# Rescheduling of an attention block kernel: projection unit order, early score tiles, value products, and the split of the output projection into heads and tails

A Trainium2 kernel in raw Bass, reviewed for correctness before it was run.

## The reference

~~~python
import numpy as np
import jax
import jax.numpy as jnp
def _softmax(x, axis=-1):
    return jax.nn.softmax(x, axis=axis)
def _gelu(x):
    return jax.nn.gelu(x, approximate=True)
def _silu(x):
    return jax.nn.silu(x)
def _sigmoid(x):
    return jax.nn.sigmoid(x)
def _layernorm(x, axis=-1, eps=1e-05):
    m = jnp.mean(x, axis=axis, keepdims=True)
    v = jnp.var(x, axis=axis, keepdims=True)
    return (x - m) / jnp.sqrt(v + eps)
def _scatter_add(tgt, idx, src, axis=0):
    return tgt.at[idx].add(src)
def _segment_sum(src, seg, n):
    return jax.ops.segment_sum(src, seg, n)
kernel_name = 'mk_seq_postln_d1_jaxref_r8_743b20'
def setup_inputs(seed: int=0):
    np.random.seed(seed)
    _w = jnp.asarray
    def _L0_attn_setup():
        import jax, jax.numpy as jnp
        import numpy as np
        B, S, D = (2, 128, 512)
        H, KVH, HD = (32, 8, 128)
        GROUPS = H // KVH
        LAT, LH = (128, 32)
        THETA = 10000.0
        SCALE = 1.0 / float(np.sqrt(HD))
        def _rope_cos_sin(seq_len, head_dim, theta):
            inv_freq = 1.0 / theta ** (jnp.arange(0, head_dim, 2, dtype=jnp.float32) / head_dim)
            t = jnp.arange(seq_len, dtype=jnp.float32)
            freqs = jnp.outer(t, inv_freq)
            emb = jnp.concatenate([freqs, freqs], axis=-1)
            return (jnp.cos(emb), jnp.sin(emb))
        def _rotate_half(x):
            h = x.shape[-1] // 2
            return jnp.concatenate([-x[..., h:], x[..., :h]], axis=-1)
        def _apply_rope(x, cos, sin):
            return x * cos[None, None] + _rotate_half(x) * sin[None, None]
        def _causal_attn(q, k, v, scale):
            s = jnp.einsum('bhqd,bhkd->bhqk', q, k) * scale
            mask = jnp.tril(jnp.ones((q.shape[2], k.shape[2]), dtype=bool))
            s = jnp.where(mask[None, None], s, jnp.finfo(s.dtype).min)
            p = jax.nn.softmax(s, axis=-1)
            return jnp.einsum('bhqk,bhkd->bhqd', p, v)
        key = jax.random.key(seed)
        ks = jax.random.split(key, 9)
        sd = 0.02
        mk = lambda k, shape: jax.random.normal(k, shape, dtype=jnp.float32) * sd
        return {'hidden_states': jax.random.normal(ks[0], (B, S, D), dtype=jnp.float32), 'w_q': mk(ks[1], (D, H * HD)), 'w_k': mk(ks[2], (D, KVH * HD)), 'w_v': mk(ks[3], (D, KVH * HD)), 'w_o': mk(ks[4], (H * HD, D)), 'w_lq': mk(ks[5], (D, LAT)), 'w_lk': mk(ks[6], (LAT, LH * HD)), 'w_lv': mk(ks[7], (D, LH * HD)), 'w_lo': mk(ks[8], (LH * HD, D))}
    _L0_attn_in = _L0_attn_setup()
    def _L0_ffn_setup():
        import jax, jax.numpy as jnp
        import numpy as np
        R = 16
        LORA_ALPHA = 16
        SCALING = LORA_ALPHA / R
        key = jax.random.key(seed)
        kx, kr, ka = jax.random.split(key, 3)
        B, S, D, DO, E = (4, 256, 512, 512, 8)
        x = jax.random.normal(kx, (B, S, D), dtype=jnp.float32)
        bound_r = 1.0 / np.sqrt(D)
        route_w = jax.random.uniform(kr, (E, D), jnp.float32, -bound_r, bound_r)
        bound_a = 1.0 / np.sqrt(D)
        A = jax.random.uniform(ka, (E, R, D), jnp.float32, -bound_a, bound_a)
        kb = jax.random.fold_in(key, 7)
        Bw = jax.random.normal(kb, (E, DO, R), dtype=jnp.float32) * 0.02
        return {'x': x, 'route_w': route_w, 'A': A, 'Bw': Bw}
    _L0_ffn_in = _L0_ffn_setup()
    _d = {'L0_attn_hidden_states': _L0_attn_in['hidden_states'], 'L0_attn_w_q': _L0_attn_in['w_q'], 'L0_attn_w_k': _L0_attn_in['w_k'], 'L0_attn_w_v': _L0_attn_in['w_v'], 'L0_attn_w_o': _L0_attn_in['w_o'], 'L0_attn_w_lq': _L0_attn_in['w_lq'], 'L0_attn_w_lk': _L0_attn_in['w_lk'], 'L0_attn_w_lv': _L0_attn_in['w_lv'], 'L0_attn_w_lo': _L0_attn_in['w_lo'], 'L0_ffn_route_w': _L0_ffn_in['route_w'], 'L0_ffn_A': _L0_ffn_in['A'], 'L0_ffn_Bw': _L0_ffn_in['Bw']}
    _x0 = _d['L0_attn_hidden_states']
    _d['L0_attn_hidden_states'] = jax.random.normal(jax.random.fold_in(jax.random.key(seed), 1), (1, 1024, 512), dtype=_x0.dtype)
    del _x0
    return _d
def reference(L0_attn_hidden_states, L0_attn_w_q, L0_attn_w_k, L0_attn_w_v, L0_attn_w_o, L0_attn_w_lq, L0_attn_w_lk, L0_attn_w_lv, L0_attn_w_lo, L0_ffn_route_w, L0_ffn_A, L0_ffn_Bw):
    def _L0_attn_ref(hidden_states, w_q, w_k, w_v, w_o, w_lq, w_lk, w_lv, w_lo):
        import jax, jax.numpy as jnp
        import numpy as np
        B, S, D = (2, 128, 512)
        H, KVH, HD = (32, 8, 128)
        GROUPS = H // KVH
        LAT, LH = (128, 32)
        THETA = 10000.0
        SCALE = 1.0 / float(np.sqrt(HD))
        def _rope_cos_sin(seq_len, head_dim, theta):
            inv_freq = 1.0 / theta ** (jnp.arange(0, head_dim, 2, dtype=jnp.float32) / head_dim)
            t = jnp.arange(seq_len, dtype=jnp.float32)
            freqs = jnp.outer(t, inv_freq)
            emb = jnp.concatenate([freqs, freqs], axis=-1)
            return (jnp.cos(emb), jnp.sin(emb))
        def _rotate_half(x):
            h = x.shape[-1] // 2
            return jnp.concatenate([-x[..., h:], x[..., :h]], axis=-1)
        def _apply_rope(x, cos, sin):
            return x * cos[None, None] + _rotate_half(x) * sin[None, None]
        def _causal_attn(q, k, v, scale):
            s = jnp.einsum('bhqd,bhkd->bhqk', q, k) * scale
            mask = jnp.tril(jnp.ones((q.shape[2], k.shape[2]), dtype=bool))
            s = jnp.where(mask[None, None], s, jnp.finfo(s.dtype).min)
            p = jax.nn.softmax(s, axis=-1)
            return jnp.einsum('bhqk,bhkd->bhqd', p, v)
        x = hidden_states
        bsz, q_len, _ = x.shape
        q = (x @ w_q).reshape(bsz, q_len, H, HD).transpose(0, 2, 1, 3)
        k = (x @ w_k).reshape(bsz, q_len, KVH, HD).transpose(0, 2, 1, 3)
        v = (x @ w_v).reshape(bsz, q_len, KVH, HD).transpose(0, 2, 1, 3)
        lq = x @ w_lq
        lk = (lq @ w_lk).reshape(bsz, q_len, LH, HD).transpose(0, 2, 1, 3)
        lv = (x @ w_lv).reshape(bsz, q_len, LH, HD).transpose(0, 2, 1, 3)
        cos, sin = _rope_cos_sin(q_len, HD, THETA)
        q = _apply_rope(q, cos, sin)
        k = _apply_rope(k, cos, sin)
        lk = _apply_rope(lk, cos, sin)
        k = jnp.repeat(k, GROUPS, axis=1)
        v = jnp.repeat(v, GROUPS, axis=1)
        attn = _causal_attn(q, k, v, SCALE)
        lat = _causal_attn(q, lk, lv, SCALE)
        attn = attn.transpose(0, 2, 1, 3).reshape(bsz, q_len, H * HD)
        lat = lat.transpose(0, 2, 1, 3).reshape(bsz, q_len, LH * HD)
        return attn @ w_o + lat @ w_lo
    def _L0_ffn_ref(x, route_w, A, Bw):
        import jax, jax.numpy as jnp
        import numpy as np
        R = 16
        LORA_ALPHA = 16
        SCALING = LORA_ALPHA / R
        logits = jnp.einsum('bsd,ed->bse', x, route_w)
        topk_v, topk_idx = jax.lax.top_k(logits, 1)
        E = logits.shape[-1]
        route_weight = jax.nn.one_hot(topk_idx[..., 0], E, dtype=logits.dtype) * topk_v
        h = jnp.einsum('bsd,erd->bser', x, A)
        wh = route_weight[..., None] * h
        out = jnp.einsum('bser,eor->bso', wh, Bw) * SCALING
        return out
    x = L0_attn_hidden_states
    x = _layernorm(x + _L0_attn_ref(x, L0_attn_w_q, L0_attn_w_k, L0_attn_w_v, L0_attn_w_o, L0_attn_w_lq, L0_attn_w_lk, L0_attn_w_lv, L0_attn_w_lo), axis=-1)
    x = _layernorm(x + _L0_ffn_ref(x, L0_ffn_route_w, L0_ffn_A, L0_ffn_Bw), axis=-1)
    return x
_drawn_inputs = setup_inputs
def setup_inputs(seed=0):
    import zlib
    import numpy as np
    out = dict(_drawn_inputs(seed))
    spreads = {}
    factors = {'L0_attn_w_q': 5.613, 'L0_attn_w_k': 5.72, 'L0_attn_w_lq': 8.0, 'L0_attn_w_lk': 8.0}
    for name, (base, spread) in spreads.items():
        noise = np.random.default_rng([zlib.crc32(name.encode()), seed]).standard_normal(out[name].shape)
        drawn = base * np.exp(spread * noise) if base else spread * noise
        out[name] = jnp.asarray(drawn.astype(out[name].dtype))
    for name, factor in factors.items():
        out[name] = (out[name] * factor).astype(out[name].dtype)
    return out
~~~

## The kernel before

This version passed the check below.

Parts that the change does not touch are left out, as marked.

~~~python
from contextlib import ExitStack
import numpy as np
import concourse.bass as bass
from concourse import mybir
P = 128
F32 = mybir.dt.float32
F32R = mybir.dt.float32r
BF16 = mybir.dt.bfloat16
ALU = mybir.AluOpType
ACT = mybir.ActivationFunctionType
AX = mybir.AxisListType
S, D = 1024, 512
H, KVH, HD = 32, 8, 128
E, R = 8, 16
GROUPS = KVH
PAIRS = 2
CT = D // P
ST = S // P
HALF = HD // 2
EPS = 1e-5
MASKED = -1e30
STEPS = 4
TILES = STEPS * ST
CHUNKS = TILES // 2
LONG_BANKS = (0, 1)
SHORT_BANK = 2
T_BANKS = (3, 4, 5)
O_BANKS = (6, 7)
R_LAG = 3
EARLY, MID = 2, 1
T_LAG = 3
LO_LAG = T_LAG + 1
PV_LONG, PV_SHORT = 1, 3
P_SLOTS = 3
P_COLS = 1152
RAW_SLOTS = 3
RAW_COLS = 1024
SEED = 1
LOADS = ("q0", "kv", "lv0", "oa0", "ob0", "q1", "lv1", "oa1", "ob1")
POOL_LO = ("q0", "k", "v", "lv0", "q1", "lv1")
SPLIT_LAST = {"q0": "q0", "kv": "v", "lv0": "lv0", "q1": "q1", "lv1": "lv1"}
OUT_PARTS = (("ob", 0, 512, 1536), ("oa", 0, 1024, 0), ("ob", 512, 512, 1024))
OUT_AFTER = (CHUNKS - 5, CHUNKS - 3, CHUNKS - 1)
STEP_WEIGHTS = ((2, 0), (2, 512), (2, 1536), (3, 1024))
UNITS = (
    [("q", 0, 0), ("q", 0, 1), ("k", 0, 0), ("k", 0, 1), ("lk", 0, 0), ("v", 0), ("lk", 0, 1), ("v", 1), ("q", 1, 0), ("v", 2),
     ("q", 1, 1), ("v", 3), ("lk", 1, 0), ("v", 4), ("lk", 1, 1), ("v", 5), ("v", 6), ("v", 7)],
    [("q", 0, 0), ("q", 0, 1), ("lk", 0, 0), ("v", 0), ("lk", 0, 1), ("v", 1), ("q", 1, 0), ("v", 2),
     ("q", 1, 1), ("v", 3), ("lk", 1, 0), ("v", 4), ("lk", 1, 1), ("v", 5), ("v", 6), ("v", 7)],
)
ROPE_UNITS = tuple([u for u, x in enumerate(units) if x[0] != "v"] for units in UNITS)
ROPES = tuple(len(x) for x in ROPE_UNITS)
LN_TILES = ST // 2
ORDER = (4, 3, 5, 2, 6, 1, 7, 0)
OUT_ORDER = tuple(2 * (ORDER[n] // 2) + x for n in (2, 3, 6, 7) for x in range(2))
FIRST_STEP = 2
HEAD = {TILES - 2 + T_LAG: (0, 1), TILES - 1 + T_LAG: (2,)}
HEADS = sum(map(len, HEAD.values()))
BANKS = 4
def chunk_after(n):
    return n // 4 * 2 + n % 2, n // ST, ORDER[n % ST] // 2
def blocks_of_product(n):
    return 2 * (ORDER[n % ST] // 2) + 2
PV_BEFORE, PV_AFTER, O_SLOT = {}, {}, {}
for _n in range(2, TILES, 4):
    _blocks = blocks_of_product(_n)
    _k = _n + T_LAG + PV_LONG
    _cut = _blocks // 2
    PV_AFTER[_k] = (_n, 0, _cut)
    PV_BEFORE[_k + 1] = (_n, _cut, _blocks)
    O_SLOT[_k + 2] = _n
for _n in range(3, TILES, 4):
    _k = _n + T_LAG + PV_SHORT
    PV_AFTER[_k] = (_n, 0, blocks_of_product(_n))
    O_SLOT[_k + 1] = _n
SLOTS = max(O_SLOT) + 1
HI_LAG = 3
def hi_at(pair, u):
    return [r for r in range(ROPES[pair]) if ROPE_UNITS[pair][r] + HI_LAG == u]
def ropes_until(pair, kind, a):
    return max(r for r, u in enumerate(ROPE_UNITS[pair]) if UNITS[pair][u][:2] == (kind, a)) + 1
def slot_of_rope(pair, r):
    return (r - ROPES[pair]) % P_SLOTS
def part_of_pt(n):
    i = ORDER[n % ST]
    return n % 2, 4 if i < 2 else 0, P * (i % 2)
def blocks_of(n):
    i = ORDER[n % ST]
    return [(0, min(i, 3) + 1)] + ([(4, i + 1)] if i > 3 else [])
UNITS_BEFORE = [sum(len(blocks_of(t)) for t in range(n)) for n in range(TILES + 1)]
T_UNITS = UNITS_BEFORE[-1]
def score_banks(n):
    return (SHORT_BANK,) if n % 2 else LONG_BANKS
def block_kernel(nc, xT, x, wlq, wq, wkv, wlk, wlv, wo, cos, sin, route_a, bwT, out):
    with ExitStack() as ctx:
        def sb(name, shape, dt=F32):
            return ctx.enter_context(nc.sbuf_tensor(name, shape, dt))
        def sem(name):
            return ctx.enter_context(nc.semaphore(name))
        ps = ctx.enter_context(nc.psum_tensor("ps", [P, 8, 512], F32))
        x_hi, x_lo = sb("x_hi", [P, CT, S], F32R), sb("x_lo", [P, CT, S], F32R)
        lq_hi, lq_lo = sb("lq_hi", [P, S], F32R), sb("lq_lo", [P, S], F32R)
        k_hi, k_lo = sb("k_hi", [P, S], F32R), sb("k_lo", [P, S], F32R)
        ql_hi, ql_lo = sb("ql_hi", [P, 4, S], F32R), sb("ql_lo", [P, 4, S], F32R)
        val_hi, val_lo = sb("val_hi", [P, 3, ST, HD], F32R), sb("val_lo", [P, 3, ST, HD], F32R)
        o_hi, o_lo = sb("o_hi", [P, 2, S], F32R), sb("o_lo", [P, 2, S], F32R)
        pt_hi, pt_lo = sb("pt_hi", [P, 2, ST * 256], F32R), sb("pt_lo", [P, 2, ST * 256], F32R)
        wlk_raw = sb("wlk_raw", [P, 256])
        wlk_hi, wlk_lo = sb("wlk_hi", [P, 256], F32R), sb("wlk_lo", [P, 256], F32R)
        raw = sb("raw", [P, RAW_SLOTS, RAW_COLS])
        probs = sb("probs", [P, P_SLOTS, P_COLS])
        acc = sb("acc", [P, ST, D])
        cos_t, sin_t = sb("cos_t", [P, S]), sb("sin_t", [P, S])
        ident = sb("ident", [P, P])
        mask = sb("mask", [P, S], BF16)
        neg_max, row_sum, inv_sum = sb("neg_max", [P, 8]), sb("row_sum", [P, 8]), sb("inv_sum", [P, 8])
        stats = sb("stats", [P, ST, 8])
# ... lines 118 to 158 left out
        def roped(pair, r):
            kind, a, h = UNITS[pair][ROPE_UNITS[pair][r]]
            return [(k if kind == "k" else ql[:, a if kind == "q" else 2 + a, :])[:, 512 * h:512 * h + 512]
                    for k, ql in ((k_hi, ql_hi), (k_lo, ql_lo))]
# ... lines 163 to 215 left out
        def _(pe):
            def three(dst, hi_lo_a, hi_lo_b, first, last=False):
                (ah, al), (bh, bl) = hi_lo_a, hi_lo_b
                pe.matmul(dst, ah, bh, start=first, stop=False, skip_group_check=True)
                pe.matmul(dst, ah, bl, start=False, stop=False, skip_group_check=True)
                return pe.matmul(dst, al, bh, start=False, stop=last, skip_group_check=True)
            def x_tile(c, t):
                return [a[:, c, P * t:P * t + P] for a in (x_hi, x_lo)]
# ... lines 224 to 240 left out
            def bank_read(g, pair, u):
                if UNITS[pair][u][0] == "v":
                    pe.wait_ge(q["val_lo_made"], per_pair(g, pair, ST, UNITS[pair][u][1] + 1))
                else:
                    pe.wait_ge(q["rope_mul"], rope_base(g, pair, ROPE_UNITS[pair].index(u) + 1))
            def unit(g, pair, u):
                kind, x = UNITS[pair][u][:2]
                bank = 4 + u % BANKS
                if u >= BANKS:
                    bank_read(g, pair, u - BANKS)
                if kind == "v":
# ... lines 252 to 257 left out
                    return
                h = UNITS[pair][u][2]
                if kind == "lk":
                    if (x, h) == (0, 0):
                        pe.wait_ge(q["wlk_lo_made"], SEED + per_pair(g, pair, 1, 1))
                    mm = three(ps[:, bank, :], [w[:, HD * x:HD * x + HD] for w in (wlk_hi, wlk_lo)],
                               [w[:, 512 * h:512 * h + 512] for w in (lq_hi, lq_lo)], True, True)
                else:
                    if (x, h) == (0, 0):
# ... lines 267 to 271 left out
            def scores(g, pair, n):
                i = ORDER[n % ST]
                a, latent = divmod(n // ST, 2)
                if n == 0:
                    pe.wait_ge(q["out_added"], SEED + per_pair(g, pair, ST, 0))
                if n % ST == 0:
                    made = max(ropes_until(pair, "q", a), ropes_until(pair, "lk", a) if latent else 0,
                               ropes_until(0, "k", 0) if pair == 0 and not latent else 0)
                    pe.wait_ge(q["rope_lo"], rope_base(g, pair, made))
                keys = (ql_hi[:, 2 + a, :], ql_lo[:, 2 + a, :]) if latent else (k_hi[:], k_lo[:])
                lhs = [w[:, a, P * i:P * i + P] for w in (ql_hi, ql_lo)]
                w = P * (i + 1) // len(score_banks(n))
                if n >= 2:
                    pe.wait_ge(q["maxed"], per_pair(g, pair, TILES, n - 1))
                for x, bank in enumerate(score_banks(n)):
                    mm = three(ps[:, bank, 0:w], lhs, [t[:, w * x:w * x + w] for t in keys], True, True)
                mm.then_inc(q["scored"], 1)
            def turn_probs(g, pair, n):
                pe.wait_ge(q["normed"], per_pair(g, pair, TILES, n + 1))
                for x, (b0, b1) in enumerate(blocks_of(n)):
                    u = UNITS_BEFORE[n] + x
                    if u >= len(T_BANKS):
                        pe.wait_ge(q["pt_lo_made"], per_pair(g, pair, T_UNITS, u - len(T_BANKS) + 1))
                    elif T_BANKS[u] >= 4:
                        bank_read(g, pair, max(x for x in range(len(UNITS[pair])) if 4 + x % BANKS == T_BANKS[u]))
                    for b in range(b0, b1):
                        mm = pe.transpose(ps[:, T_BANKS[u % len(T_BANKS)], P * (b - b0):P * (b - b0) + P],
                                          probs_of(n)[:, P * b:P * b + P], ident[:])
                    mm.then_inc(q["turned"], 1)
            def with_values(g, pair, n, j0, j1):
                m, step, c = chunk_after(n)
                a, latent = divmod(step, 2)
                last = 2 * c + 1
                half, first, _ = part_of_pt(n)
                if j0 == 0:
                    pe.wait_ge(q["pt_lo_made"], per_pair(g, pair, T_UNITS, UNITS_BEFORE[n + 1]))
                    if m == 0:
                        pe.wait_ge(q["val_lo_made"], per_pair(g, pair, ST, ST))
                        pe.wait_ge(q["rope_mul"], rope_base(g, pair, ROPES[pair]))
                    if m >= len(O_BANKS):
                        pe.wait_ge(q["o_lo_made"], per_pair(g, pair, CHUNKS, m - len(O_BANKS) + 1))
                vals = [w[:, 1 + a if latent else 0] for w in (val_hi, val_lo)]
                for j in range(j0, j1):
                    q0 = P if j == last else 0
                    at = 256 * (first + j)
                    mm = three(ps[:, O_BANKS[m % len(O_BANKS)], 256 * (m % 2) + q0:256 * (m % 2) + 256], [w[:, j, :] for w in vals],
                               [w[:, half, at + q0:at + 256] for w in (pt_hi, pt_lo)], j == 0, j == last)
                if j1 == last + 1:
                    mm.then_inc(q["pv_mm"], 1)
            def outputs(g, pair, y, head=False):
                t = OUT_ORDER[y]
                begun = y < HEADS
                if head:
                    pe.wait_ge(q["maxed"], per_pair(g, pair, TILES, TILES - (y < 2)))
                    pe.wait_ge(q["wo_lo"], SEED + per_pair(g, pair, len(OUT_PARTS), 1))
                    pe.wait_ge(q["o_lo_made"], per_pair(g, pair, CHUNKS, (FIRST_STEP + 1) * ST // 2))
                else:
                    pe.wait_ge(q["o_lo_made"], per_pair(g, pair, CHUNKS, 3 * ST // 2 + y // 2 + 1))
                if y >= 4:
                    pe.wait_ge(q["out_added"], SEED + per_pair(g, pair, ST, y - 3))
                for step in (FIRST_STEP,) if head else (0, 1, 3) if begun else (2, 0, 1, 3):
                    a, latent = divmod(step, 2)
                    lhs = [w[:, a, P * t:P * t + P] for w in ((ql_hi, ql_lo) if latent else (o_hi, o_lo))]
                    made, at = STEP_WEIGHTS[step]
                    if y == 0 and not head:
                        pe.wait_ge(q["wo_lo"], SEED + per_pair(g, pair, len(OUT_PARTS), made))
                    mm = three(ps[:, y % 4, :], lhs, [w[:, 1, at:at + D] for w in (pt_hi, pt_lo)],
                               step == FIRST_STEP, step == STEPS - 1)
                if not head:
                    mm.then_inc(q["out_mm"], 1)
            pe.sem_inc(q["pv_mm"], SEED)
            pe.sem_inc(q["out_mm"], SEED)
            latent_query()
            pe.wait_ge(q["const_made"], 2)
            tables()
            pe.wait_ge(q["lq_lo_made"], 2)
            with pe.Fori(0, GROUPS) as g:
                for pair in range(PAIRS):
                    for u in range(len(UNITS[pair])):
                        if u == len(UNITS[pair]) - 2:
                            for n in range(EARLY):
                                scores(g, pair, n)
                        if u == len(UNITS[pair]) - 1:
                            for n in range(EARLY, EARLY + MID):
                                scores(g, pair, n)
                        unit(g, pair, u)
                    for k in range(SLOTS):
                        for y in HEAD.get(k, ()):
                            outputs(g, pair, y, head=True)
                        if EARLY + MID <= k < TILES:
                            scores(g, pair, k)
                        if k in PV_BEFORE:
                            with_values(g, pair, *PV_BEFORE[k])
                        if 0 <= k - T_LAG < TILES:
                            turn_probs(g, pair, k - T_LAG)
                        if k in PV_AFTER:
                            with_values(g, pair, *PV_AFTER[k])
                    for y in range(ST):
                        outputs(g, pair, y)
            ra = raw[:, 0, 0:CT * (E + E * R)].rearrange("p (c n) -> p c n", c=CT)
            for t in range(ST + 2):
                if t < ST:
                    pe.wait_ge(q["x1_made"], t + 1)
                    if t >= 2:
                        pe.wait_ge(q["x1T_made"], t - 1)
                    for c in range(CT):
                        mm = pe.transpose(ps[:, t % 2, P * c:P * c + P], acc[:, t, P * c:P * c + P], ident[:])
                    mm.then_inc(q["x1_turned"], 1)
                if t >= 2:
                    if t == 2:
                        pe.wait_ge(q["ffn_in"], 32)
                        pe.wait_ge(q["out_added"], SEED + GROUPS * PAIRS * ST)
                    pe.wait_ge(q["x1T_made"], t - 1)
                    for c in range(CT):
                        mm = pe.matmul(ps[:, 4 + (t - 2) // 2, 256 * (t % 2):256 * (t % 2) + E + E * R],
                                       probs[:].rearrange("p b n -> p (b n)")[:, 512 * ((t - 2) % 6) + P * c:512 * ((t - 2) % 6) + P * c + P],
                                       ra[:, c, :], start=c == 0 and t % 2 == 0, stop=c == CT - 1 and t % 2 == 1,
                                       skip_group_check=True)
                    mm.then_inc(q["logits_mm"], 1)
            for t in range(ST + 1):
                if t < ST:
                    pe.wait_ge(q["wh_made"], t + 1)
                    if t >= 2:
                        pe.wait_ge(q["whT_made"], t - 1)
                    pe.transpose(ps[:, t % 2, 0:P], raw[:, 2, P * t:P * t + P], ident[:]).then_inc(q["wh_turned"], 1)
                if t >= 1:
                    pe.wait_ge(q["whT_made"], t)
                    if t >= 3:
                        pe.wait_ge(q["y_added"], t - 2)
                    pe.matmul(ps[:, 2 + (t - 1) % 2, :], probs[:, 0, P * ((t - 1) % 2):P * ((t - 1) % 2) + P],
                              raw[:, 1, 0:D], start=True, stop=True).then_inc(q["y_mm"], 1)
        @block.scalar
        def _(act):
            def hi(dst, src):
                return nc.scalar.activation(dst, src, ACT.Copy)
            def weights_hi(g, name):
                load_landed(act, g, "kv" if name in ("k", "v") else name)
                hi(parts(name)[0], raw_part(name)).then_inc(q["w_hi"], 1)
            def output_hi(g, pair, n):
                m, step, c = chunk_after(n)
                a, latent = divmod(step, 2)
                act.wait_ge(q["pv_mm"], SEED + per_pair(g, pair, CHUNKS, m + 1))
                hi((ql_hi if latent else o_hi)[:, a, 256 * c:256 * c + 256],
                   ps[:, O_BANKS[m % len(O_BANKS)], 256 * (m % 2):256 * (m % 2) + 256]).then_inc(q["o_hi_made"], 1)
                if m in OUT_AFTER:
                    part = OUT_AFTER.index(m)
                    if part < 2:
                        load_landed(act, g, f"{OUT_PARTS[part][0]}{pair}")
                    src, h, _ = output_weights(part, pair)
                    hi(h, src).then_inc(q["wo_hi"], 1)
            def probs_hi(g, pair, n):
                half, first, q0 = part_of_pt(n)
                dst = pt_hi[:, half, :].rearrange("p (j n) -> p j n", j=ST)
                for x, (b0, b1) in enumerate(blocks_of(n)):
                    u = UNITS_BEFORE[n] + x
                    act.wait_ge(q["turned"], per_pair(g, pair, T_UNITS, u + 1))
                    hi(dst[:, first + b0:first + b1, q0:q0 + P],
                       ps[:, T_BANKS[u % len(T_BANKS)], 0:P * (b1 - b0)].rearrange("p (j n) -> p j n", n=P)
                       ).then_inc(q["pt_hi_made"], 1)
            def exponentials(g, pair, n):
                act.wait_ge(q["maxed"], per_pair(g, pair, TILES, n + 1))
                dst = probs_of(n)
                nc.scalar.activation(dst, dst, ACT.Exp, bias=neg_max[:, n % 8:n % 8 + 1], scale=-1.0,
                                     accum_out=row_sum[:, n % 8:n % 8 + 1]).then_inc(q["exped"], 1)
            def rope_hi(g, pair, r):
                act.wait_ge(q["rope_add"], rope_base(g, pair, r + 1))
                hi(roped(pair, r)[0], probs[:, slot_of_rope(pair, r), 0:512]).then_inc(q["rope_hi"], 1)
            xraw = acc[:].rearrange("p t n -> p (t n)").rearrange("p (c n) -> p c n", c=CT)
            act.wait_ge(q["wlq_in"], 16)
            hi(pt_hi[:, 0, 0:512], probs[:, 0, 0:512]).then_inc(q["wlq_hi_made"], 1)
            for c in range(CT):
                act.wait_ge(x_in[c], 16)
                hi(x_hi[:, c, :], xraw[:, c, :]).then_inc(q["x_hi_made"], 1)
            for n in range(2):
                act.wait_ge(q["lq_mm"], n + 1)
                hi(lq_hi[:, 512 * n:512 * n + 512], ps[:, 4 + n, :]).then_inc(q["lq_hi_made"], 1)
            with act.Fori(0, GROUPS) as g:
                for pair in range(PAIRS):
                    act.wait_ge(q["pv_mm"], SEED + per_pair(g, pair, CHUNKS, 0))
                    act.wait_ge(q["wlk_in"], g * 32 + 16 * (pair + 1))
                    weights_hi(g, f"q{pair}")
                    hi(wlk_hi[:], wlk_raw[:]).then_inc(q["wlk_hi_made"], 1)
                    if pair == 0:
                        weights_hi(g, "k")
                    act.wait_ge(q["out_mm"], SEED + per_pair(g, pair, ST, 0))
                    if pair == 0:
                        weights_hi(g, "v")
                    weights_hi(g, f"lv{pair}")
                    for u in range(len(UNITS[pair])):
                        if u == len(UNITS[pair]) - 2:
                            for n in range(EARLY):
                                exponentials(g, pair, n)
                        for r in hi_at(pair, u):
                            rope_hi(g, pair, r)
                        if UNITS[pair][u][0] == "v":
                            t, v0 = UNITS[pair][u][1], pair
                            act.wait_ge(q["val_mm"], per_pair(g, pair, ST, t + 1))
                            hi(val_hi[:, v0:3, t, :], ps[:, 4 + u % BANKS, HD * v0:3 * HD].rearrange("p (a d) -> p a d", d=HD)
                               ).then_inc(q["val_hi_made"], 1)
                    for k in range(SLOTS):
                        if k in O_SLOT:
                            output_hi(g, pair, O_SLOT[k])
                        if 0 <= k - T_LAG < TILES:
                            probs_hi(g, pair, k - T_LAG)
                        if EARLY <= k < TILES:
                            exponentials(g, pair, k)
            def roots(signal, made):
                for half in range(2):
                    ts = slice(LN_TILES * half, LN_TILES * (half + 1))
                    act.wait_ge(q[signal], half + 1)
                    nc.scalar.activation(root[:, ts], ve[:, ts], ACT.Sqrt).then_inc(q[made], 1)
            roots("ve_made", "root_made")
            for t in range(ST):
                act.wait_ge(q["x1_turned"], t + 1)
                if t >= 6:
                    act.wait_ge(q["logits_mm"], t - 5)
                nc.scalar.activation(probs[:].rearrange("p b n -> p (b n)")[:, 512 * (t % 6):512 * (t % 6) + 512],
                                     ps[:, t % 2, :], ACT.Copy).then_inc(q["x1T_made"], 1)
            act.wait_ge(q["logits_mm"], ST)
            for t in range(ST):
                act.wait_ge(q["wh_turned"], t + 1)
                if t >= 2:
                    act.wait_ge(q["y_mm"], t - 1)
                nc.scalar.activation(probs[:, 0, P * (t % 2):P * (t % 2) + P], ps[:, t % 2, 0:P],
                                     ACT.Copy).then_inc(q["whT_made"], 1)
            roots("ve2_made", "root2_made")
        @block.gpsimd
        def _(pool):
            pool.sem_inc(q["w_lo_pool"], SEED)
            pool.sem_inc(q["wlk_lo_made"], SEED)
            chain = [0]
            def link(ins):
                chain[0] += 1
                ins.then_inc(q["const_made"], 1)
                pool.wait_ge(q["const_made"], chain[0])
            link(nc.gpsimd.memset(ident[:], 0.0))
            link(nc.gpsimd.affine_select(out=ident[:], in_=ident[:], compare_op=ALU.not_equal, fill=1.0, base=0,
# ... lines 509 to 512 left out
            link(nc.gpsimd.iota(order[:], pattern=[[-1, E]], base=E, channel_multiplier=0,
                                allow_small_or_imprecise_dtypes=True))
            def weights_lo(g, name):
                pool.wait_ge(q["w_hi"], g * len(POOL_LO) + (POOL_LO.index(name) + 1))
                h, l = parts(name)
                nc.gpsimd.tensor_tensor(l, raw_part(name), h, ALU.subtract).then_inc(q["w_lo_pool"], 1)
            with pool.Fori(0, GROUPS) as g:
                for pair in range(PAIRS):
# ... lines 521 to 527 left out
                    for r in range(ROPES[pair] + 1):
# ... lines 529 to 532 left out
                        if r >= 1:
                            pool.wait_ge(q["rope_hi"], rope_base(g, pair, r))
                            h, l = roped(pair, r - 1)
                            nc.gpsimd.tensor_tensor(l, probs[:, slot_of_rope(pair, r - 1), 0:512], h, ALU.subtract
                                                    ).then_inc(q["rope_lo"], 1)
                    for k in range(TILES):
                        b = probs_of(k)
                        pool.wait_ge(q["inverted"], per_pair(g, pair, TILES, k + 1))
                        nc.gpsimd.tensor_tensor(b, b, inv_sum[:, k % 8:k % 8 + 1].to_broadcast([P, b.shape[-1]]),
                                                ALU.mult).then_inc(q["normed"], 1)
        @block.vector
        def _(dve):
# ... lines 545 to 569 left out
            def rope(g, pair, r):
# ... lines 571 to 574 left out
                src, b = ps[:, 4 + u % BANKS, :], probs[:, slot_of_rope(pair, r), :]
                cols = slice(512 * UNITS[pair][u][2], 512 * UNITS[pair][u][2] + 512)
                nc.vector.tensor_tensor(b[:, 0:512], src, cos_t[:, cols], ALU.mult)
                nc.vector.tensor_tensor(b[0:HALF, 512:1024], src[HALF:P], sin_t[HALF:P, cols], ALU.mult)
                nc.vector.tensor_tensor(b[HALF:P, 512:1024], src[0:HALF], sin_t[0:HALF, cols], ALU.mult
                                        ).then_inc(q["rope_mul"], 1)
            def values_lo(g, pair, u):
                t, v0 = UNITS[pair][u][1], pair
                dve.wait_ge(q["val_hi_made"], per_pair(g, pair, ST, t + 1))
                lo(val_lo[:, v0:3, t, :], ps[:, 4 + u % BANKS, HD * v0:3 * HD].rearrange("p (a d) -> p a d", d=HD),
                   val_hi[:, v0:3, t, :]).then_inc(q["val_lo_made"], 1)
            def probs_lo(g, pair, n):
                half, first, q0 = part_of_pt(n)
                h, l = (w[:, half, :].rearrange("p (j n) -> p j n", j=ST) for w in (pt_hi, pt_lo))
                for x, (b0, b1) in enumerate(blocks_of(n)):
                    u = UNITS_BEFORE[n] + x
                    dve.wait_ge(q["pt_hi_made"], per_pair(g, pair, T_UNITS, u + 1))
                    lo(l[:, first + b0:first + b1, q0:q0 + P],
                       ps[:, T_BANKS[u % len(T_BANKS)], 0:P * (b1 - b0)].rearrange("p (j n) -> p j n", n=P),
                       h[:, first + b0:first + b1, q0:q0 + P]).then_inc(q["pt_lo_made"], 1)
            def row_max(g, pair, n):
                dve.wait_ge(q["scored"], per_pair(g, pair, TILES, n + 1))
                wait_probs_free(dve, g, pair, n)
                w, b = P * (ORDER[n % ST] + 1), len(score_banks(n))
                dve.sem_inc(q["scores_seen"], 1)
                nc.vector.tensor_tensor_reduce(
                    out=probs_of(n).rearrange("p (b n) -> p b n", b=b), in0=scores_of(n),
                    in1=mask[:, S - w:S].rearrange("p (b n) -> p b n", b=b), scale=-1.0, scalar=-MASKED,
                    op0=ALU.add, op1=ALU.min, accum_out=neg_max[:, n % 8:n % 8 + 1]).then_inc(q["maxed"], 1)
            def inverse(g, pair, n):
                dve.wait_ge(q["exped"], per_pair(g, pair, TILES, n + 1))
                nc.vector.reciprocal(inv_sum[:, n % 8:n % 8 + 1], row_sum[:, n % 8:n % 8 + 1]
                                     ).then_inc(q["inverted"], 1)
            def output_lo(g, pair, n):
                m, step, c = chunk_after(n)
                a, latent = divmod(step, 2)
                h, l = (w[:, a, 256 * c:256 * c + 256] for w in ((ql_hi, ql_lo) if latent else (o_hi, o_lo)))
                dve.wait_ge(q["o_hi_made"], per_pair(g, pair, CHUNKS, m + 1))
                lo(l, ps[:, O_BANKS[m % len(O_BANKS)], 256 * (m % 2):256 * (m % 2) + 256], h).then_inc(q["o_lo_made"], 1)
                if m in OUT_AFTER:
                    part = OUT_AFTER.index(m)
                    src, h, l = output_weights(part, pair)
                    dve.wait_ge(q["wo_hi"], per_pair(g, pair, len(OUT_PARTS), part + 1))
                    lo(l, src, h).then_inc(q["wo_lo"], 1)
            with dve.Fori(0, GROUPS) as g:
                for pair in range(PAIRS):
                    last = len(UNITS[pair]) - 1
                    for u in range(last + 1):
                        if u >= 1 and UNITS[pair][u - 1][0] == "v":
                            values_lo(g, pair, u - 1)
                        if UNITS[pair][u][0] != "v":
                            rope(g, pair, ROPE_UNITS[pair].index(u))
                        if u == last - 1:
                            for n in range(EARLY):
                                row_max(g, pair, n)
                        if u == last:
                            for n in range(EARLY):
                                inverse(g, pair, n)
                            for n in range(EARLY, EARLY + MID):
                                row_max(g, pair, n)
                    values_lo(g, pair, last)
                    for k in range(SLOTS):
                        if 0 <= k - LO_LAG < TILES:
                            probs_lo(g, pair, k - LO_LAG)
                        if EARLY + MID <= k < TILES:
                            row_max(g, pair, k)
                        if EARLY <= k - 1 < TILES:
                            inverse(g, pair, k - 1)
                        if k in O_SLOT:
                            output_lo(g, pair, O_SLOT[k])
                    for y, t in enumerate(OUT_ORDER):
                        dve.wait_ge(q["out_mm"], SEED + per_pair(g, pair, ST, y + 1))
                        nc.vector.tensor_tensor(acc[:, t, :], ps[:, y % 4, :], acc[:, t, :], ALU.add
                                                ).then_inc(q["out_added"], 1)
            def link(name, count, ins):
                count[0] += 1
                ins.then_inc(q[name], 1)
                dve.wait_ge(q[name], count[0])
            def moments(name, count, half):
                for aggregate in (False, True):
                    for t in range(LN_TILES * half, LN_TILES * (half + 1)):
                        (nc.vector.bn_aggr(stats[:, t, 6:8], stats[:, t, 0:6]) if aggregate else
                         nc.vector.bn_stats(stats[:, t, 0:6], acc[:, t, :])).then_inc(q[name], 1)
                    count[0] += LN_TILES
                    dve.wait_ge(q[name], count[0])
            def var_eps(half, signal):
                ts = slice(LN_TILES * half, LN_TILES * (half + 1))
                nc.vector.tensor_scalar(ve[:, ts], stats[:, ts, 7], EPS, None, ALU.add).then_inc(q[signal], 1)
            def inverse_root(name, count, half, signal):
                ts = slice(LN_TILES * half, LN_TILES * (half + 1))
                dve.wait_ge(q[signal], half + 1)
                link(name, count, nc.vector.reciprocal(rstd[:, ts], root[:, ts]))
                link(name, count, nc.vector.tensor_tensor(newton[:, ts], rstd[:, ts], rstd[:, ts], ALU.mult))
                link(name, count, nc.vector.tensor_tensor(newton[:, ts], newton[:, ts], ve[:, ts], ALU.mult))
                link(name, count, nc.vector.tensor_scalar(newton[:, ts], newton[:, ts], -0.5, 1.5, ALU.mult, ALU.add))
                link(name, count, nc.vector.tensor_tensor(rstd[:, ts], rstd[:, ts], newton[:, ts], ALU.mult))
            def finish(count, half):
                inverse_root("ln2_chain", count, half, "root2_made")
                for t in range(LN_TILES * half, LN_TILES * (half + 1)):
                    normalize(t).then_inc(q["finished"], 1)
# ... lines 675 to 682 left out
            for half in range(2):
                inverse_root("ln_chain", ln, half, "root_made")
                for t in range(LN_TILES * half, LN_TILES * (half + 1)):
                    normalize(t).then_inc(q["x1_made"], 1)
            def step(ins):
                chain[0] += 1
                ins.then_inc(q["route_chain"], 1)
# ... lines 690 to 693 left out
            logits, equal, ranked, first, weight = (route[:, i] for i in range(5))
            step(nc.vector.tensor_copy(logits, mix[:, :, 0:E]))
            step(nc.vector.tensor_reduce(top[:], logits, AX.X, ALU.max))
            step(nc.vector.tensor_tensor(equal, logits, top[:, :, None].to_broadcast([P, ST, E]), ALU.is_equal))
            step(nc.vector.tensor_tensor(ranked, equal, order[:, None, :].to_broadcast([P, ST, E]), ALU.mult))
            step(nc.vector.tensor_reduce(top2[:], ranked, AX.X, ALU.max))
            step(nc.vector.tensor_tensor(first, ranked, top2[:, :, None].to_broadcast([P, ST, E]), ALU.is_equal))
            step(nc.vector.tensor_tensor(weight, first, top[:, :, None].to_broadcast([P, ST, E]), ALU.mult))
            for t in range(ST):
                nc.vector.tensor_tensor(raw[:, 2, P * t:P * t + P].rearrange("p (e r) -> p e r", e=E),
# ... lines 704 to 723 left out
def kernel(**inputs):
# ... lines 725 to 748 left out
    arrays = {k: np.ascontiguousarray(v) for k, v in arrays.items()}
    nc = bacc.Bacc("TRN2", target_bir_lowering=False, num_devices=1)
    args = [nc.dram_tensor(k, v.shape, F32, kind="ExternalInput").ap() for k, v in arrays.items()]
    out = nc.dram_tensor("out", (S, D), F32, kind="ExternalOutput").ap()
# ... lines 753 to 756 left out
~~~

## The change

The change smooths the schedule of each pair of heads. Rope units move ahead of most value units, so the first two score tiles can start three units before the end instead of two. The long value product becomes one run of matmuls instead of two halves. All three head starts of the output projection are issued together at slot 33, and `outputs` now takes an explicit list of steps. The tails of rows 0 and 1 can then run steps 0 and 1 before either needs step 3.

~~~diff
--- before.py
+++ after.py
@@ -27,8 +27,9 @@
 T_BANKS = (3, 4, 5)
 O_BANKS = (6, 7)
 R_LAG = 3
 EARLY, MID = 2, 1
+EARLY_UNIT = 3
 T_LAG = 3
 LO_LAG = T_LAG + 1
 PV_LONG, PV_SHORT = 1, 3
 P_SLOTS = 3
@@ -42,20 +43,20 @@
 OUT_PARTS = (("ob", 0, 512, 1536), ("oa", 0, 1024, 0), ("ob", 512, 512, 1024))
 OUT_AFTER = (CHUNKS - 5, CHUNKS - 3, CHUNKS - 1)
 STEP_WEIGHTS = ((2, 0), (2, 512), (2, 1536), (3, 1024))
 UNITS = (
-    [("q", 0, 0), ("q", 0, 1), ("k", 0, 0), ("k", 0, 1), ("lk", 0, 0), ("v", 0), ("lk", 0, 1), ("v", 1), ("q", 1, 0), ("v", 2),
-     ("q", 1, 1), ("v", 3), ("lk", 1, 0), ("v", 4), ("lk", 1, 1), ("v", 5), ("v", 6), ("v", 7)],
-    [("q", 0, 0), ("q", 0, 1), ("lk", 0, 0), ("v", 0), ("lk", 0, 1), ("v", 1), ("q", 1, 0), ("v", 2),
-     ("q", 1, 1), ("v", 3), ("lk", 1, 0), ("v", 4), ("lk", 1, 1), ("v", 5), ("v", 6), ("v", 7)],
+    [("q", 0, 0), ("q", 0, 1), ("k", 0, 0), ("k", 0, 1), ("lk", 0, 0), ("v", 0), ("lk", 0, 1), ("v", 1), ("q", 1, 0),
+     ("q", 1, 1), ("lk", 1, 0), ("v", 2), ("lk", 1, 1), ("v", 3), ("v", 4), ("v", 5), ("v", 6), ("v", 7)],
+    [("q", 0, 0), ("q", 0, 1), ("lk", 0, 0), ("v", 0), ("lk", 0, 1), ("v", 1), ("q", 1, 0),
+     ("q", 1, 1), ("lk", 1, 0), ("v", 2), ("lk", 1, 1), ("v", 3), ("v", 4), ("v", 5), ("v", 6), ("v", 7)],
 )
 ROPE_UNITS = tuple([u for u, x in enumerate(units) if x[0] != "v"] for units in UNITS)
 ROPES = tuple(len(x) for x in ROPE_UNITS)
 LN_TILES = ST // 2
 ORDER = (4, 3, 5, 2, 6, 1, 7, 0)
 OUT_ORDER = tuple(2 * (ORDER[n] // 2) + x for n in (2, 3, 6, 7) for x in range(2))
 FIRST_STEP = 2
-HEAD = {TILES - 2 + T_LAG: (0, 1), TILES - 1 + T_LAG: (2,)}
+HEAD = {TILES - 2 + T_LAG: (0, 1, 2)}
 HEADS = sum(map(len, HEAD.values()))
 BANKS = 4
 def chunk_after(n):
     return n // 4 * 2 + n % 2, n // ST, ORDER[n % ST] // 2
@@ -64,11 +65,9 @@
 PV_BEFORE, PV_AFTER, O_SLOT = {}, {}, {}
 for _n in range(2, TILES, 4):
     _blocks = blocks_of_product(_n)
     _k = _n + T_LAG + PV_LONG
-    _cut = _blocks // 2
-    PV_AFTER[_k] = (_n, 0, _cut)
-    PV_BEFORE[_k + 1] = (_n, _cut, _blocks)
+    PV_BEFORE[_k + 1] = (_n, 0, _blocks)
     O_SLOT[_k + 2] = _n
 for _n in range(3, TILES, 4):
     _k = _n + T_LAG + PV_SHORT
     PV_AFTER[_k] = (_n, 0, blocks_of_product(_n))
@@ -317,28 +316,27 @@
                     mm = three(ps[:, O_BANKS[m % len(O_BANKS)], 256 * (m % 2) + q0:256 * (m % 2) + 256], [w[:, j, :] for w in vals],
                                [w[:, half, at + q0:at + 256] for w in (pt_hi, pt_lo)], j == 0, j == last)
                 if j1 == last + 1:
                     mm.then_inc(q["pv_mm"], 1)
-            def outputs(g, pair, y, head=False):
+            def outputs(g, pair, y, steps):
                 t = OUT_ORDER[y]
-                begun = y < HEADS
-                if head:
+                if steps == (FIRST_STEP,):
                     pe.wait_ge(q["maxed"], per_pair(g, pair, TILES, TILES - (y < 2)))
                     pe.wait_ge(q["wo_lo"], SEED + per_pair(g, pair, len(OUT_PARTS), 1))
                     pe.wait_ge(q["o_lo_made"], per_pair(g, pair, CHUNKS, (FIRST_STEP + 1) * ST // 2))
-                else:
+                if steps[-1] == STEPS - 1:
                     pe.wait_ge(q["o_lo_made"], per_pair(g, pair, CHUNKS, 3 * ST // 2 + y // 2 + 1))
                 if y >= 4:
                     pe.wait_ge(q["out_added"], SEED + per_pair(g, pair, ST, y - 3))
-                for step in (FIRST_STEP,) if head else (0, 1, 3) if begun else (2, 0, 1, 3):
+                for step in steps:
                     a, latent = divmod(step, 2)
                     lhs = [w[:, a, P * t:P * t + P] for w in ((ql_hi, ql_lo) if latent else (o_hi, o_lo))]
                     made, at = STEP_WEIGHTS[step]
-                    if y == 0 and not head:
+                    if y == 0:
                         pe.wait_ge(q["wo_lo"], SEED + per_pair(g, pair, len(OUT_PARTS), made))
                     mm = three(ps[:, y % 4, :], lhs, [w[:, 1, at:at + D] for w in (pt_hi, pt_lo)],
                                step == FIRST_STEP, step == STEPS - 1)
-                if not head:
+                if steps[-1] == STEPS - 1:
                     mm.then_inc(q["out_mm"], 1)
             pe.sem_inc(q["pv_mm"], SEED)
             pe.sem_inc(q["out_mm"], SEED)
             latent_query()
@@ -347,28 +345,32 @@
             pe.wait_ge(q["lq_lo_made"], 2)
             with pe.Fori(0, GROUPS) as g:
                 for pair in range(PAIRS):
                     for u in range(len(UNITS[pair])):
-                        if u == len(UNITS[pair]) - 2:
+                        if u == len(UNITS[pair]) - EARLY_UNIT:
                             for n in range(EARLY):
                                 scores(g, pair, n)
                         if u == len(UNITS[pair]) - 1:
                             for n in range(EARLY, EARLY + MID):
                                 scores(g, pair, n)
                         unit(g, pair, u)
                     for k in range(SLOTS):
                         for y in HEAD.get(k, ()):
-                            outputs(g, pair, y, head=True)
+                            outputs(g, pair, y, (FIRST_STEP,))
                         if EARLY + MID <= k < TILES:
                             scores(g, pair, k)
                         if k in PV_BEFORE:
                             with_values(g, pair, *PV_BEFORE[k])
                         if 0 <= k - T_LAG < TILES:
                             turn_probs(g, pair, k - T_LAG)
                         if k in PV_AFTER:
                             with_values(g, pair, *PV_AFTER[k])
-                    for y in range(ST):
-                        outputs(g, pair, y)
+                    for steps in ((0, 1), (3,)):
+                        for y in range(2):
+                            outputs(g, pair, y, steps)
+                    outputs(g, pair, 2, (0, 1, 3))
+                    for y in range(HEADS, ST):
+                        outputs(g, pair, y, (2, 0, 1, 3))
             ra = raw[:, 0, 0:CT * (E + E * R)].rearrange("p (c n) -> p c n", c=CT)
             for t in range(ST + 2):
                 if t < ST:
                     pe.wait_ge(q["x1_made"], t + 1)
@@ -457,9 +459,9 @@
                     if pair == 0:
                         weights_hi(g, "v")
                     weights_hi(g, f"lv{pair}")
                     for u in range(len(UNITS[pair])):
-                        if u == len(UNITS[pair]) - 2:
+                        if u == len(UNITS[pair]) - EARLY_UNIT:
                             for n in range(EARLY):
                                 exponentials(g, pair, n)
                         for r in hi_at(pair, u):
                             rope_hi(g, pair, r)
@@ -623,9 +625,9 @@
                         if u >= 1 and UNITS[pair][u - 1][0] == "v":
                             values_lo(g, pair, u - 1)
                         if UNITS[pair][u][0] != "v":
                             rope(g, pair, ROPE_UNITS[pair].index(u))
-                        if u == last - 1:
+                        if u == len(UNITS[pair]) - EARLY_UNIT:
                             for n in range(EARLY):
                                 row_max(g, pair, n)
                         if u == last:
                             for n in range(EARLY):
~~~

## The check

The check is the build for the chip, then a run in the instruction-level simulator with its race detector on. The run must end, and the outputs must be finite and agree with the reference within bounds. The ways it can end:

A. it passes
B. a data race: two accesses to the same memory (SBUF, PSUM or DRAM) that nothing orders, a PSUM bank conflict among them
C. a semaphore race: a wait that different increments can meet, or an increment or clear that is not ordered with a wait and can change what the wait sees
D. deadlock or hang: instructions wait on each other for ever, whether the build finds the cycle, the simulator stops, or the run times out
E. NaN or inf turns up in an output or on the way
F. wrong values: finite, but they differ from the reference by more than the check allows
G. a read of memory that was never written or still holds another tile's data, or an access out of bounds
H. the build refuses the kernel: no space, an operand or instruction that the hardware rules do not allow, or a check of the builder such as low-precision accumulation
I. the chip stops the program with an error

## The review, before the run

Numbers used: TILES = 32, T_LAG = 3, CHUNKS = 16, SLOTS = 39.

**Unit reorder.** Rope units are now 0,1,2,3,4,6,8,9,10,12 for pair 0 and 0,1,2,4,6,7,8,10 for pair 1. `hi_at` puts the last `rope_hi` at unit 15 and unit 13, both inside the loop. `bank_read`, `roped` and `slot_of_rope` all derive from the tables. Every unit waits for the reader of unit u-4, and DVE handles that reader earlier in its own order. Safe.

**Early tiles at len-3.** In pair 0, probability slots 0 and 1 were last held by ropes 7 and 8 (units 9 and 10). Their `rope_hi` runs at units 12 and 13, before the exponentials at 15. Pool makes the low part of rope 8 after adding rope 9, which DVE multiplies at unit 12. `row_max` 0 and 1 at unit 15 can therefore proceed. Rope 9 holds slot 2, which `row_max` 0 and 1 do not need. Pair 1 has the same shape. The body of `wait_probs_free` is not shown, but the old order already ran early exponentials before the last `rope_hi`. Safe.

**Whole long product.** `PV_BEFORE[_k + 1] = (_n, 0, _blocks)` puts tile 2 at slot 7, ahead of `turn_probs` of tile 4. Tile 4 overwrites half 0 of `pt_hi`. `probs_hi(4)` waits on `turned`, which PE raises after those matmuls; the Trainium skill's page "TensorE: Matmul & The Clock Gate" says matmuls complete in program order. `O_SLOT` is unchanged, and the `o_lo_made` wait for m = 2 is met at DVE slot 8. Safe.

**Head banks.** Rows 0, 1 and 2 use banks 0, 1 and 2. The head waits for `maxed` 31 or 32. `row_max(31)` runs at DVE slot 31 and needs only PE work up to slot 31, so moving row 2 from slot 34 to 33 is safe. Only step 2 starts a bank, and the tails accumulate, so splitting (0,1) from (3) is numerically fine. `out_mm` is still raised in y order, once per row.

**`wo_lo` waits in `outputs`.** This place deserves the least trust. The head has its own wait for one part: `pe.wait_ge(q["wo_lo"], SEED + per_pair(g, pair, len(OUT_PARTS), 1))`. The loop wait used to be guarded by `if y == 0 and not head:`. It is now `if y == 0:`, so the head of row 0 also executes it with step 2. `STEP_WEIGHTS[2]` is `(2, 1536)`, so PE waits for two parts. The old code never read that 2 for row 0, because row 0's tail was (0, 1, 3).

Who provides part 2, and when:
- `OUT_AFTER` is (11, 13, 15). Part 0 follows chunk 11 (tile 23, O_SLOT 30), so one increment exists by then.
- The second increment follows chunk 13, which is tile 27 at O_SLOT 34. DVE's `output_lo(27)` waits for `o_hi_made` and `wo_hi`.
- ScalarE's `output_hi(27)` first waits for `pv_mm` at SEED + 14 in the first pair.
- That fourteenth product is `with_values` for tile 27. Its slot is 27 + 3 + 3 = 33, in `PV_AFTER`.

In PE's slot 33 the order is heads, `turn_probs(30)`, then `PV_AFTER`. PE stops at the head of row 0 with `pv_mm` at SEED + 13 and `wo_lo` at SEED + 1. It waits for SEED + 2, which depends on a matmul behind it in its own queue. ScalarE then waits for PE, DVE for ScalarE, and PE for DVE.

No other shown code raises `wo_lo` per part. The hidden lines presumably hold only the seed, as the SEED terms in the waits imply. The cycle closes in group 0, pair 0, before any output is stored.

**Other letters.** Shapes, dtypes and allocations are unchanged, so a refusal or an unwritten read is unlikely. Nothing earlier in the first pair loses an ordering edge.

Chances: A 3%, B 2%, C 1%, D 91%, E 0.5%, F 1%, G 0.5%, H 0.5%, I 0.5%.

Forecast: D

## The result

The version deadlocked.

~~~text
DeadlockException: Deadlock detected!
simulate(): machine quiescent with 14 timeline(s) still parked — deadlock:
  core 0 I-1264: parked on DeviceAcquire { device: Engine { engine: PE, component: WAIT_STAGE }, role: OTHER, parts: DeviceParts { mask: 65535, mode: 0 } }
  core 0 I-1264: parked on SemWait { wait: SyncWait { sync_type: semaphore, id: 118, ant_name: Some("wo_lo"), wait_mode: sem_ge_reg, wait_value: None, wait_reg: Some("PE_tmp_255") }, receive_overhead_ns: 29 }
  core 0 I-1265: parked on DeviceAcquire { device: Engine { engine: PE, component: WAIT_STAGE }, role: OTHER, parts: DeviceParts { mask: 65535, mode: 0 } }
  core 0 I-1266: parked on DeviceAcquire { device: Engine { engine: PE, component: WAIT_STAGE }, role: OTHER, parts: DeviceParts { mask: 65535, mode: 0 } }
  core 0 I-1269: parked on DeviceAcquire { device: Engine { engine: PE, component: WAIT_STAGE }, role: OTHER, parts: DeviceParts { mask: 65535, mode: 0 } }
  core 0 I-131: parked on SemWait { wait: SyncWait { sync_type: semaphore, id: 118, ant_name: Some("wo_lo"), wait_mode: sem_ge_reg, wait_value: None, wait_reg: Some("SP_tmp_128") }, receive_overhead_ns: 0 }
  core 0 I-3283: parked on SemWait { wait: SyncWait { sync_type: semaphore, id: 134, ant_name: Some("turned"), wait_mode: sem_ge_reg, wait_value: None, wait_reg: Some("Activation_tmp_3280") }, receive_overhead_ns: 8 }
  core 0 I-3285: parked on DeviceAcquire { device: Engine { engine: Activation, component: WAIT_STAGE }, role: OTHER, parts: DeviceParts { mask: 65535, mode: 0 } }
  core 0 I-4060: parked on SemWait { wait: SyncWait { sync_type: semaphore, id: 115, ant_name: Some("w_hi"), wait_mode: sem_ge_reg, wait_value: None, wait_reg: Some("Pool_tmp_4057") }, receive_overhead_ns: 35 }
  core 0 I-4062: parked on DeviceAcquire { device: Engine { engine: Pool, component: WAIT_STAGE }, role: OTHER, parts: DeviceParts { mask: 65535, mode: 0 } }
  core 0 I-4889: parked on SemWait { wait: SyncWait { sync_type: semaphore, id: 135, ant_name: Some("pt_hi_made"), wait_mode: sem_ge_reg, wait_value: None, wait_reg: Some("DVE_tmp_4886") }, receive_overhead_ns: 7 }
  core 0 I-4891: parked on DeviceAcquire { device: Engine { engine: DVE, component: WAIT_STAGE }, role: OTHER, parts: DeviceParts { mask: 65535, mode: 0 } }
  Core 0: ACT waits for PE, PE waits for DVE, DVE waits for ACT.
  The program has branches, so an instruction said to be still to come may never run.
[cut]
~~~

## The repair

A later version passed the same check. Against the failing version:

~~~diff
--- before.py
+++ after.py
@@ -36,19 +36,19 @@
 P_COLS = 1152
 RAW_SLOTS = 3
 RAW_COLS = 1024
 SEED = 1
 LOADS = ("q0", "kv", "lv0", "oa0", "ob0", "q1", "lv1", "oa1", "ob1")
 POOL_LO = ("q0", "k", "v", "lv0", "q1", "lv1")
 SPLIT_LAST = {"q0": "q0", "kv": "v", "lv0": "lv0", "q1": "q1", "lv1": "lv1"}
 OUT_PARTS = (("ob", 0, 512, 1536), ("oa", 0, 1024, 0), ("ob", 512, 512, 1024))
 OUT_AFTER = (CHUNKS - 5, CHUNKS - 3, CHUNKS - 1)
-STEP_WEIGHTS = ((2, 0), (2, 512), (2, 1536), (3, 1024))
+STEP_WEIGHTS = ((2, 0), (2, 512), (1, 1536), (3, 1024))
 UNITS = (
     [("q", 0, 0), ("q", 0, 1), ("k", 0, 0), ("k", 0, 1), ("lk", 0, 0), ("v", 0), ("lk", 0, 1), ("v", 1), ("q", 1, 0),
      ("q", 1, 1), ("lk", 1, 0), ("v", 2), ("lk", 1, 1), ("v", 3), ("v", 4), ("v", 5), ("v", 6), ("v", 7)],
     [("q", 0, 0), ("q", 0, 1), ("lk", 0, 0), ("v", 0), ("lk", 0, 1), ("v", 1), ("q", 1, 0),
      ("q", 1, 1), ("lk", 1, 0), ("v", 2), ("lk", 1, 1), ("v", 3), ("v", 4), ("v", 5), ("v", 6), ("v", 7)],
 )
 ROPE_UNITS = tuple([u for u, x in enumerate(units) if x[0] != "v"] for units in UNITS)
 ROPES = tuple(len(x) for x in ROPE_UNITS)
 LN_TILES = ST // 2
@@ -315,19 +315,18 @@
                     at = 256 * (first + j)
                     mm = three(ps[:, O_BANKS[m % len(O_BANKS)], 256 * (m % 2) + q0:256 * (m % 2) + 256], [w[:, j, :] for w in vals],
                                [w[:, half, at + q0:at + 256] for w in (pt_hi, pt_lo)], j == 0, j == last)
                 if j1 == last + 1:
                     mm.then_inc(q["pv_mm"], 1)
             def outputs(g, pair, y, steps):
                 t = OUT_ORDER[y]
                 if steps == (FIRST_STEP,):
                     pe.wait_ge(q["maxed"], per_pair(g, pair, TILES, TILES - (y < 2)))
-                    pe.wait_ge(q["wo_lo"], SEED + per_pair(g, pair, len(OUT_PARTS), 1))
                     pe.wait_ge(q["o_lo_made"], per_pair(g, pair, CHUNKS, (FIRST_STEP + 1) * ST // 2))
                 if steps[-1] == STEPS - 1:
                     pe.wait_ge(q["o_lo_made"], per_pair(g, pair, CHUNKS, 3 * ST // 2 + y // 2 + 1))
                 if y >= 4:
                     pe.wait_ge(q["out_added"], SEED + per_pair(g, pair, ST, y - 3))
                 for step in steps:
                     a, latent = divmod(step, 2)
                     lhs = [w[:, a, P * t:P * t + P] for w in ((ql_hi, ql_lo) if latent else (o_hi, o_lo))]
                     made, at = STEP_WEIGHTS[step]
~~~

## Which parts matter

Each of these was run through the same check:

- only the part of the repair at lines 45 to 45 (from `STEP_WEIGHTS = ((2, 0), (2, 512), (2, 1536), (3, 1024))`) of the failing version: passed the check
- only the part of the repair at lines 324 to 324 (from `pe.wait_ge(q["wo_lo"], SEED + per_pair(g, pair, len(OUT_PARTS), 1))`) of the failing version: deadlocked, as before

## Why

**The fault.** `outputs` used to guard its second wait on `wo_lo` with `if y == 0 and not head:`. The change made this `if y == 0:`, so the head of row 0, called as `outputs(g, pair, y, (FIRST_STEP,))`, now runs that wait too. For step 2 it reads `STEP_WEIGHTS[2]`, which is `(2, 1536)`, and so asks for two finished parts of the output weights. The old code never waited on that 2 for row 0: its head skipped the wait and its tail was `(0, 1, 3)`.

**Where the parts come from.** `OUT_AFTER` is (11, 13, 15). The first part follows chunk 11, which is tile 23, at `O_SLOT` 30. The second follows chunk 13, which is tile 27, at `O_SLOT` 34. The head runs on PE at slot TILES - 2 + T_LAG = 33.

**Code order of waiters and holders, first pass through slot 33.**
- PE, slot 33: the heads come first, then `turn_probs(30)`, then the product of tile 27 from `PV_AFTER`. PE stops in row 0's head with one part made.
- ACT, slot 33: `probs_hi(30)` waits for a count of `turned` that PE reaches only in `turn_probs(30)`, behind the head. ACT's `output_hi(27)` comes after that, in slot 34.
- DVE, slot 34: `probs_lo(30)` waits for `pt_hi_made`, raised by ACT's `probs_hi(30)`. DVE's `output_lo(27)`, which raises the second `wo_lo`, is the last item of the same slot.

So PE waits for DVE, DVE for ACT and ACT for PE. The trace shows these three waits, PE on `wo_lo`, ACT on `turned`, DVE on `pt_hi_made`, and sums them up as "ACT waits for PE, PE waits for DVE, DVE waits for ACT." Pool, parked on `w_hi`, which ACT raises, and SP, parked on `wo_lo`, are stuck behind the cycle rather than part of it.

Even with `probs_hi(30)` out of the way, a second cycle would stand: `output_hi(27)` needs `pv_mm` from tile 27's product, which PE issues after the head.

**The repair.** Setting the entry to `(1, 1536)` removes the fault. Run alone, it passed. It is a cure and not a weaker check: `OUT_PARTS[0]` is `("ob", 0, 512, 1536)`, so the 512 columns that step 2 reads at 1536 are the first part. The old head also waited for exactly one. The other entries agree: steps 0 and 1 read from columns 0 and 512, which the second part fills, and step 3 reads from column 1024, which the third fills.

Deleting the head's own wait, `pe.wait_ge(q["wo_lo"], SEED + per_pair(g, pair, len(OUT_PARTS), 1))`, does nothing for the fault. Run alone, it deadlocked as before. With the table corrected, row 0's loop wait asks for the same count, and rows 1 and 2 follow it in PE's order, so the deletion is a tidy-up.

The new unit order, `EARLY_UNIT`, the undivided long product, the merged heads and the split tails all stay in the version that passed. Row 0's head already stood at slot 33 before the change.

**Not settled.** The trace, as far as it is printed, gives no wait value, tile or trip. The tile numbers come from counting the code. The first group and first pair follow from every pass meeting the same order. Which of the head's two `wo_lo` waits held PE is settled by the runs of the parts. The bodies of `per_pair` and `output_weights`, and SP's code, are among the lines left out.

## On a chip

A chip would hang too (not run): the cycle is made of semaphore waits in the program itself, and an unsatisfiable set of waits is one of the causes of a hang that the Trainium skill's page "Debugging Trainium Hangs" lists. The transposes behind PE's wait would not overtake it, since the Trainium skill's page "TensorE: Matmul & The Clock Gate" says only weight loads are pulled ahead and matmuls stay in program order.

## The review in hindsight

The review was right. The deciding step was to compare the guard `if y == 0 and not head:` with `if y == 0:`, look up the value the head would now read, `(2, 1536)`, and place the second `wo_lo` increment at slot 34 against the head at slot 33.

One part is less exact than it could be. It closed the cycle through "ScalarE's `output_hi(27)` first waits for `pv_mm` at SEED + 14", and on DVE through `output_lo(27)`. Neither engine gets that far. ACT's slot 33 holds `probs_hi(30)`, which waits for `turned`, and DVE's slot 34 begins with `probs_lo(30)`, which waits for `pt_hi_made`; the trace shows those two. The review had already listed PE's slot 33 as "heads, `turn_probs(30)`, then `PV_AFTER`", so walking the ACT and DVE loops slot by slot would have given the first blocking waits. The link it named is also unsatisfiable, so the verdict did not depend on the difference.

## What to carry to other kernels

When a guard on a wait is dropped or two call forms are merged, list every call that now reaches the wait and look up the count each one asks for; a table entry no path used before may be wrong and harmless until then. For each new wait, find the increment that meets it and check that nothing the producer needs stands behind the wait in the waiter's own queue. Walk each engine's slot from its first item, because the first blocked wait may come earlier than the one that raises the needed semaphore.
